# A change to a kernel

A Trainium2 kernel in raw Bass. Each change is traced through the code before it is run; then its result is given, and at the end why.

## The inputs

From the reference program:

~~~python
kernel_name = 'mk_adaln_ffn_d1_seqx_r8_1f7107'
~~~

The reference program's inputs, by name, type and shape:

~~~text
x: float32 [32, 32, 256]
itok_B_1_198: int32 [32]
L0_cond_weights: float32 [200, 32, 32]
L0_ffn_gate_w: float32 [256, 8]
L0_ffn_w1: float32 [8, 256, 1024]
L0_ffn_b1: float32 [8, 1024]
L0_ffn_w2: float32 [8, 1024, 256]
L0_ffn_b2: float32 [8, 256]
L0_ffn_wd: float32 [8, 256, 32]
L0_ffn_wu: float32 [8, 32, 256]
L0_ffn_sw1: float32 [256, 1024]
L0_ffn_sb1: float32 [1024]
L0_ffn_sw2: float32 [1024, 256]
L0_ffn_sb2: float32 [256]
L0_ffn_swd: float32 [256, 32]
L0_ffn_swu: float32 [32, 256]
~~~

## The kernel

This version passes the check below. Parts that the changes do not touch are left out, as marked.

~~~python
from contextlib import ExitStack
import concourse.bass as bass
from concourse import mybir
F32 = mybir.dt.float32
F32R = mybir.dt.float32r
BF16 = mybir.dt.bfloat16
I32 = mybir.dt.int32
U32 = mybir.dt.uint32
ALU = mybir.AluOpType
ACT = mybir.ActivationFunctionType
AX_X = mybir.AxisListType.X
P = 128
B, C, D = 32, 32, 256
T = B * C
NT = T // P
SPT = P // C
E, K = 8, 2
H = 4 * D
RANK = 32
CAP = int(T * 1.25 / E)
SLOTS = K * CAP
SHARED_SCALE = 0.2
KD = D // P
NF = H // P
HT = NF + 1
HALF = T // 2
HTILES = HALF // P
QUARTER = HALF // 2
QTILES = QUARTER // P
EARLY = HTILES + QTILES
LAST = E + 2
ROW = D + 4
VALUES = 5
ST = (SLOTS + P - 1) // P
ST_ROWS = [min(P, SLOTS - s * P) for s in range(ST)]
LEAST = K * T // E
TILES = [ST] * (E - 1) + [LEAST // P]
SCATTERS = sum(TILES)
CHUNKS = 4
LATE_LO = 1
FC = H // CHUNKS
FT = NF // CHUNKS
FEW = 2 * P + P // 4
STEP = P // 8
COUNT_AT = 4
MAP_AT = 2
TOKENS_AFTER = (3, 4, 5, 6)
ROWS_FROM = E // 2
STEPS_AT = (2, 4)
SIZES = [FEW - STEP * sum(r >= s for s in STEPS_AT) for r in range(E)]
WARM_UP = 6
ON_DVE, ON_ACT, ON_POOL = ((1, 0), (1, 1)), ((0, 3), (0, 2), (1, 3)), ((0, 1), (0, 0), (1, 2))
OUT_OF_REACH = -1.0e30
PAST_END = float(1 << 20)
N_BIAS1, N_SBIAS1 = E * NF, NF
N_BIAS = N_BIAS1 + N_SBIAS1
LOW = 3 * RANK
LOW_GATE = LOW + 2 * E
def build(nc, x, itok, cond_w, gate_w, w1, b1, w2, b2, wd, wu, sw1, sb1, sw2, sb2, swd, swu, out, slot_rows, cond_rows):
    with ExitStack() as ctx:
        def sb(name, shape, dt=F32):
            return ctx.enter_context(nc.sbuf_tensor(name, shape, dt))
        def bank(name):
            return ctx.enter_context(nc.psum_tensor(name, [P, 512], F32))
        def sem(name):
            return ctx.enter_context(nc.semaphore(name))
        hid_ps = [bank(f"hid_ps{i}") for i in range(3)]
        y_ps = [bank(f"y_ps{i}") for i in range(2)]
        turn_ps = [bank(f"turn_ps{i}") for i in range(2)]
        row_ps = bank("row_ps")
        ident = sb("ident", [P, P])
        before = sb("before", [P, P], BF16)
        ones = sb("ones", [P, P], BF16)
        rank_of = sb("rank_of", [P, NT, E])
        used = sb("used", [P, K, E])
        used_by = sb("used_by", [P, E])
        count16 = sb("count16", [P, K, E])
        tie = sb("tie", [P, E])
        is_more = sb("is_more", [P, E, E])
        rank_at = sb("rank_at", [P, E])
        has_rank = sb("has_rank", [P, E, E])
# ... lines 82 to 126 left out
        cond_g = sb("cond_g", [B, C * C])
        cond_diag = sb("cond_diag", [P, NT, P])
        token_row = sb("token_row", [P, NT, D])
        base = sb("base", [P, NT, D])
# ... lines 131 to 151 left out
        wu_s = [sb(f"wu_s{i}", [P, D], F32R) for i in range(2)]
        gelu_f = sb("gelu_f", [P, 3, HALF])
        scores = token_row[0:2 * E, :, :].rearrange("p t f -> p (t f)")[:, 0:T]
        xct_f = base[:, :, :].rearrange("p t f -> p (t f)").rearrange("p (k n) -> p k n", k=KD)
        cond_t = gelu_f[0:C, :, :].rearrange("p r n -> p (r n)")[:, 0:C * B]
        hid_h = sb("hid_h", [P, NF, HALF], F32R)
        hid_l = sb("hid_l", [P, NF, HALF], F32R)
        low_s = sb("low_s", [P, HALF], F32R)
        low_last = xct_h[:, 0, 0:QUARTER]
        itok_in = sem("itok_in")
        x_loaded = [sem(f"x_loaded{h}") for h in range(2)]
        gate_in = sem("gate_in")
        biases_in = sem("biases_in")
        w1_in = sem("w1_in")
        wd_in = sem("wd_in")
        w2_in = sem("w2_in")
        wu_in = sem("wu_in")
        cond_in = sem("cond_in")
        w1b_in = sem("w1b_in")
        slots_in = [sem(f"slots_in{i}") for i in range(2)]
        x_rows_out = [sem(f"x_rows_out{h}") for h in range(2)]
        spare_out = sem("spare_out")
        base_out = sem("base_out")
        combined = sem("combined")
        consts = sem("consts")
        ident_made = sem("ident_made")
        empty_made = sem("empty_made")
        diag_zero = sem("diag_zero")
        cond_turned = sem("cond_turned")
        diag_dve = sem("diag_dve")
        diag_act = sem("diag_act")
        diag_pool = sem("diag_pool")
        xct_made = sem("xct_made")
        xct_hi = sem("xct_hi")
        xct_lo = sem("xct_lo")
        xct_kept = sem("xct_kept")
        rows_made = sem("rows_made")
        rows_copied = sem("rows_copied")
        rows_zero = sem("rows_zero")
        warm_set = sem("warm_set")
        low_ready = sem("low_ready")
        gate_hi = sem("gate_hi")
        gate_lo = sem("gate_lo")
        logits_made = sem("logits_made")
        scores_copied = sem("scores_copied")
        bias_turned = sem("bias_turned")
        bias_ready = sem("bias_ready")
        route = sem("route")
        centred = sem("centred")
        expd_made = sem("expd_made")
        chosen_made = sem("chosen_made")
        pos_made = sem("pos_made")
        ranking = sem("ranking")
        used_copied = sem("used_copied")
        order_known = sem("order_known")
        rank_ready = sem("rank_ready")
        bias_picked = sem("bias_picked")
        bias_sorted = sem("bias_sorted")
        keyed_made = sem("keyed_made")
# ... lines 211 to 217 left out
        w2_hi = sem("w2_hi")
# ... lines 219 to 225 left out
        low_last_made = sem("low_last_made")
        y_made = sem("y_made")
        base_done = sem("base_done")
        sums_back = sem("sums_back")
        y_copied = sem("y_copied")
        y_turned = sem("y_turned")
        y_weighted = sem("y_weighted")
        slots_turned = sem("slots_turned")
        slots_hi = sem("slots_hi")
        slots_lo = sem("slots_lo")
        side_math = sem("side_math")
        sources_known = sem("sources_known")
        slots_sided = sem("slots_sided")
        x_v = x.rearrange("b c f -> (b c) f").rearrange("(t p) f -> p t f", p=P)
        out_v = out[0:T, :].rearrange("(t p) f -> p t f", p=P)
        spare_v = out[T:T + SLOTS, :].rearrange("(p j) f -> p j f", p=64)
        cond_v = cond_w.rearrange("s c d -> s (c d)")
        cond_dc = cond_g[:, :].rearrange("b (c d) -> b d c", c=C)
        diag_v = cond_t.rearrange("c (d t g) -> c g t d", d=C, g=SPT)
        sw1_v = sw1.rearrange("(k p) f -> p k f", p=P)
        swd_v = swd.rearrange("(k p) r -> p k r", p=P)
        sw2_v = sw2.rearrange("(t p) f -> p t f", p=P)
        x_rows = slot_rows.rearrange("a b -> (a b)")[0:T * D].rearrange("(t f) -> t f", f=D)
        x_rows_v = x_rows.rearrange("(t p) f -> p t f", p=P)
        w1_v = w1.rearrange("e (k p) f -> e p k f", p=P)
        w2_v = w2.rearrange("e (t p) f -> e p t f", p=P)
        wd_v = wd.rearrange("e (k p) r -> e p k r", p=P)
        def hid_count(u, j):
            return u * HT + (j + 1) - (1 if u == LAST else 0)
        def diag_part(half, g):
            d = slice(half * (C // 2), (half + 1) * (C // 2))
            return cond_diag[g * C:(g + 1) * C, :, g * C + d.start:g * C + d.stop], diag_v[:, g, :, d]
        def hid_before(v):
            return v * HT
        def wd_pair(v, par):
            if v > 0:
                return wd_h[par][:, :, :, :], wd_l[par][:, :, :, :]
            return [w[:, :, 0:LOW].rearrange("p k (g r) -> p k g r", g=3) for w in (low_gate_h, low_gate_l)]
        def made_count(u, j):
            if u == 1 and j == 0:
                return 2
            return hid_count(u, j) + (1 if u == 0 and j > 0 else 0)
        def hid_banks(u):
            if u == 0:
                six = [hid_ps[2], y_ps[1], y_ps[0], hid_ps[0], hid_ps[1], turn_ps[1]]
                return six + six[:HT - len(six)]
            if u == 1:
                return [row_ps] + [hid_ps[j % 3] for j in range(1, HT)]
            return turn_ps + hid_ps + turn_ps[:1] + hid_ps
        def hid_bank(u, j):
            return hid_banks(u)[j]
        def held_by(u, j):
            tiles = [i for i in range(1 if u == LAST else 0, j) if hid_banks(u)[i] is hid_banks(u)[j]]
            return tiles[-1] if tiles else None
        token_bank = [hid_bank(0, j) for j in TOKENS_AFTER]
        rows_bank = [y_ps[0], y_ps[1], row_ps]
        def rows_tiles(e):
            return [ST - 1] * (TILES[e] == ST) + list(range(ST - 1))
        TURNED_AT = 2
        def y_before(v):
            return EARLY + sum(KD if e < ROWS_FROM else TILES[e] for e in range(v - 2))
        block = ctx.enter_context(nc.Block())
        @block.sync
        def _(sp):
# ... lines 290 to 305 left out
            def load_second(v):
                sp.wait_ge(w2_lo, v * CHUNKS)
                sp.dma_start(w2_raw[:, :, :], w2_v[at_rank[v]] if v <= E else sw2_v).then_inc(w2_in, 16)
# ... lines 309 to 311 left out
            sp.dma_start(wd_raw[:, :, :], swd_v).then_inc(wd_in, 16)
            sp.wait_ge(cond_in, 16)
            sp.dma_start(x_in[:, HTILES:NT, :], x_v[:, HTILES:NT, :]).then_inc(x_loaded[1], 16)
            sp.dma_start(w1_raw[:, :, 0:H // 2], sw1_v[:, :, 0:H // 2]).then_inc(w1_in, 16)
# ... lines 316 to 321 left out
            for h in range(2):
                sp.wait_ge(rows_copied, (h + 1) * NT // 4)
                half = slice(h * HTILES, (h + 1) * HTILES)
                sp.dma_start(x_rows_v[:, half, :], token_row[:, half, :]).then_inc(x_rows_out[h], 16)
            load_first(1)
            load_second(1)
# ... lines 328 to 348 left out
        def _(pool):
            pool.memset(ident[:, :], 0.0).then_inc(ident_made, 1)
            pool.wait_ge(ident_made, 1)
            pool.affine_select(out=ident[:, :], in_=ident[:, :], compare_op=ALU.not_equal, fill=1.0, base=0,
                               pattern=[[-1, P]], channel_multiplier=1).then_inc(ident_made, 1)
            pool.memset(ones[:, :], 1.0).then_inc(consts, 1)
            pool.wait_ge(itok_in, 16)
            pool.indirect_dma_start(
                out=cond_g[:, :], out_offset=None, in_=cond_v,
                in_offset=bass.IndirectOffsetOnAxis(ap=itok_col[:, 0:1].bitcast(U32), axis=0)).then_inc(cond_in, 16)
            pool.memset(empty_row[:, :], 0.0).then_inc(empty_made, 1)
            pool.iota(rank_of[:, :, :], pattern=[[0, NT], [-1, E]], base=E, channel_multiplier=0,
                      allow_small_or_imprecise_dtypes=True).then_inc(consts, 1)
            pool.wait_ge(consts, 2)
            pool.affine_select(out=before[:, :], in_=ones[:, :], compare_op=ALU.is_gt, fill=0.0, base=0,
                               pattern=[[1, P]], channel_multiplier=-1).then_inc(consts, 1)
            pool.iota(place_number[:, :], pattern=[[1, P]], base=0, channel_multiplier=0,
                      allow_small_or_imprecise_dtypes=True).then_inc(consts, 1)
            pool.iota(tile_number[:, :, :, :], pattern=[[0, NT], [0, K], [1, ST]], base=0, channel_multiplier=0,
                      allow_small_or_imprecise_dtypes=True).then_inc(consts, 1)
            pool.iota(spare_row[:, :, :], pattern=[[0, E], [P, ST]], base=T + 1, channel_multiplier=1,
                      allow_small_or_imprecise_dtypes=True).then_inc(consts, 1)
            pool.iota(values[:, :, :, 0], pattern=[[0, NT], [0, K]], base=1, channel_multiplier=1,
                      allow_small_or_imprecise_dtypes=True).then_inc(consts, 1)
            pool.iota(values[:, :, :, 1], pattern=[[1, NT], [0, K]], base=0, channel_multiplier=0,
                      allow_small_or_imprecise_dtypes=True).then_inc(consts, 1)
            for i in range(2):
                pool.memset(slot_in[i][:, ST - 1, :], 0.0).then_inc(consts, 1)
            pool.iota(row_of[:, :, :], pattern=[[1, E], [0, E]], base=0, channel_multiplier=0,
                      allow_small_or_imprecise_dtypes=True).then_inc(consts, 1)
            pool.iota(col_of[:, :, :], pattern=[[0, E], [1, E]], base=0, channel_multiplier=0,
                      allow_small_or_imprecise_dtypes=True).then_inc(consts, 1)
            def wd_hi_part(v, par):
                if v >= 2:
                    pool.wait_ge(hid_made, hid_before(v))
                pool.wait_ge(wd_in, 16 * (v + 1))
                pool.tensor_copy(wd_pair(v, par)[0], wd_raw[:, :, :].unsqueeze(2).to_broadcast(
                    [P, KD, 3, RANK])).then_inc(wd_hi, 1)
            def wu_hi_part(v, par):
                if v >= 2:
                    pool.wait_ge(y_made, y_before(v))
                pool.wait_ge(wu_in, 64 * (v + 1))
                pool.tensor_copy(wu_s[par][:, :], wu_raw[:, :]).then_inc(wu_hi, 1)
            def gather(e, par):
                if e >= 2:
                    pool.wait_ge(slots_turned, (e - 1) * KD)
                for s in range(TILES[e]):
                    n = ST_ROWS[s]
                    pool.indirect_dma_start(
                        out=slot_in[par][0:n, s, :], out_offset=None, in_=x_rows,
                        in_offset=bass.IndirectOffsetOnAxis(ap=slot_src[0:n, e, s:s + 1].bitcast(U32),
                                                            axis=0)).then_inc(slots_in[par], 16)
            def combine(e, par):
                pool.wait_ge(y_weighted, e * ST + 1)
                if e > 0:
                    pool.wait_ge(combined, e * (16 * ST))
                for i, s in enumerate(rows_tiles(e) if e >= ROWS_FROM else range(ST)):
                    n = ST_ROWS[s]
                    if i > 0:
                        pool.wait_ge(y_weighted, e * ST + i + 1)
                    pool.indirect_dma_start(
                        out=out, out_offset=bass.IndirectOffsetOnAxis(ap=slot_tok[0:n, e, s:s + 1].bitcast(U32), axis=0),
                        in_=y_row[0:n, s, :], in_offset=None,
                        compute_op=ALU.add).then_inc(combined, 16)
            wd_hi_part(0, 0)
            pool.wait_ge(wd_hi, 1)
            pool.wait_ge(diag_zero, 1)
            for i, (half, g) in enumerate(ON_POOL):
                pool.wait_ge(cond_turned, half + 1)
                pool.tensor_copy(*diag_part(half, g)).then_inc(diag_pool, 1)
                pool.wait_ge(diag_pool, i + 1)
            pool.wait_ge(w2_in, 16)
            for c in range(CHUNKS):
                pool.tensor_copy(w2_h[0][:, c * FT:(c + 1) * FT, :],
                                 w2_raw[:, c * FT:(c + 1) * FT, :]).then_inc(w2_hi, 1)
            wu_hi_part(0, 0)
            ranks = [0]
            def rank(ins):
                ranks[0] += 1
                ins.then_inc(ranking, 1)
                pool.wait_ge(ranking, ranks[0])
            def rank_experts():
                pool.wait_ge(used_copied, 1)
                pool.wait_ge(consts, 12)
                rank(pool.tensor_scalar(count16[:, :, :], used_raw[:, :, :], float(CAP), float(E), ALU.min, ALU.mult))
                rank(pool.tensor_tensor(tie[:, :], count16[:, 0, :], count16[:, 1, :], ALU.add))
                rank(pool.tensor_tensor(tie[:, :], tie[:, :], col_of[:, 0, :], ALU.subtract))
                rank(pool.tensor_tensor(is_more[:, :, :], tie[:, :].unsqueeze(1).to_broadcast([P, E, E]),
                                        tie[:, :].unsqueeze(2).to_broadcast([P, E, E]), ALU.subtract))
                rank(pool.tensor_scalar(is_more[:, :, :], is_more[:, :, :], 0.0, None, ALU.is_gt))
                rank(pool.tensor_tensor(is_more[:, :, 0:4], is_more[:, :, 0:4], is_more[:, :, 4:8], ALU.add))
                rank(pool.tensor_tensor(is_more[:, :, 0:2], is_more[:, :, 0:2], is_more[:, :, 2:4], ALU.add))
                rank(pool.tensor_tensor(rank_at[:, :], is_more[:, :, 0], is_more[:, :, 1], ALU.add))
                rank(pool.tensor_tensor(has_rank[:, :, :], rank_at[:, :].unsqueeze(1).to_broadcast([P, E, E]),
                                        row_of[:, :, :], ALU.subtract))
                rank(pool.tensor_scalar(has_rank[:, :, :], has_rank[:, :, :], 0.0, None, ALU.is_equal))
                rank(pool.tensor_tensor(is_more[:, :, :], has_rank[:, :, :], col_of[:, :, :], ALU.mult))
                rank(pool.tensor_tensor(is_more[:, :, 0:4], is_more[:, :, 0:4], is_more[:, :, 4:8], ALU.add))
                rank(pool.tensor_tensor(is_more[:, :, 0:2], is_more[:, :, 0:2], is_more[:, :, 2:4], ALU.add))
                rank(pool.tensor_tensor(tie[:, :], is_more[:, :, 0], is_more[:, :, 1], ALU.add))
                pool.tensor_copy(order[:, :], tie[:, :]).then_inc(order_known, 1)
                for i, s in enumerate(STEPS_AT):
                    ins = pool.tensor_scalar(steps_down[:, i, :], rank_at[:, :], float(s), float(STEP), ALU.is_ge, ALU.mult)
                ins.then_inc(rank_ready, 1)
# ... lines 453 to 461 left out
            def period(e, par):
                if e + 2 < E:
                    gather(e + 2, par)
                if e + 2 <= E:
                    wd_hi_part(e + 2, par)
                wu_hi_part(e + 2, par)
                if e == 1:
                    pool.wait_ge(base_out, 48)
                    pool.wait_ge(spare_out, 16)
                if e > 0:
                    combine(e - 1, 1 - par)
            for e in range(E):
                period(e, e % 2)
            combine(7, 1)
        @block.scalar
        def _(act):
            act.dma_start(bias_rows[0:N_BIAS1, :], b1.rearrange("e (t p) -> (e t) p", p=P)).then_inc(biases_in, 16)
            act.dma_start(bias_rows[N_BIAS1:N_BIAS1 + N_SBIAS1, :],
                          sb1.rearrange("(t p) -> t p", p=P)).then_inc(biases_in, 16)
            def w1_chunk(v, par, c):
                if c == 0:
                    act.wait_ge(w1_in, 16 * (v + 1))
                act.activation(w1_h[par][:, :, c * FC:(c + 1) * FC], w1_raw[:, :, c * FC:(c + 1) * FC],
                               ACT.Copy).then_inc(w1_hi, 1)
            def w2_chunk(v, par, c):
                if c == 0:
                    act.wait_ge(w2_in, 16 * (v + 1))
                    if v >= 2:
                        act.wait_ge(y_made, y_before(v))
                act.activation(w2_h[par][:, c * FT:(c + 1) * FT, :], w2_raw[:, c * FT:(c + 1) * FT, :],
                               ACT.Copy).then_inc(w2_hi, 1)
            act.wait_ge(warm_set, 1)
            act.activation(warm_act[:, :], warm_act[:, :], ACT.Gelu)
            act.wait_ge(gate_in, 16)
            act.activation(low_gate_h[:, :, LOW:LOW + E], gate_raw[:, :, :], ACT.Copy).then_inc(gate_hi, 1)
            act.wait_ge(diag_zero, 1)
            for half, g in ON_ACT:
                act.wait_ge(cond_turned, half + 1)
                act.activation(*diag_part(half, g), ACT.Copy).then_inc(diag_act, 1)
            act.wait_ge(bias_turned, 1)
            act.activation(bias_t[:, :], row_ps[:, 0:N_BIAS], ACT.Copy).then_inc(bias_ready, 1)
            def xct_hi_half(h):
                for k in range(KD):
                    act.wait_ge(xct_made, h * KD + k + 1)
                    src = hid_ps[k] if h == 0 else turn_ps[k]
                    act.activation(xct_h[:, k, h * HALF:(h + 1) * HALF], src[:, :], ACT.Copy).then_inc(xct_hi, 1)
            def copy_rows(b):
                act.wait_ge(rows_made, b + 1)
                act.activation(token_row[:, 2 * b:2 * b + 2, :],
                               token_bank[b][:, :].rearrange("p (t f) -> p t f", t=2), ACT.Copy).then_inc(rows_copied, 1)
            def keep_xct(h):
                for k in range(KD):
                    act.wait_ge(xct_lo, h * KD + k + 1)
                    src = hid_ps[k] if h == 0 else turn_ps[k]
                    act.activation(xct_f[:, k, h * HALF:(h + 1) * HALF], src[:, :], ACT.Copy).then_inc(xct_kept, 1)
            xct_hi_half(0)
            xct_hi_half(1)
            for c in range(CHUNKS // 2):
                w1_chunk(0, 0, c)
            keep_xct(1)
            def gelu_tile(u, j, n, bias):
                act.wait_ge(hid_made, made_count(u, j))
                if u == 1 and j == 0:
                    act.wait_ge(y_made, HTILES)
                if u == 0 and j < 3:
                    pass
                else:
                    act.wait_ge(hid_split, hid_count(u, j) - 3)
# ... lines 530 to 536 left out
            def slots_hi_part():
                for k in range(KD):
                    act.activation(xs_h[:, k, :], turn_ps[k][:, 0:SLOTS], ACT.Copy).then_inc(slots_hi, 1)
            shared_bias = lambda f: bias_t[:, N_BIAS1 + f:N_BIAS1 + f + 1]
            for j in range(HT):
# ... lines 542 to 547 left out
                if j == COUNT_AT:
                    act.wait_ge(pos_made, 1)
                    act.activation(used_raw[:, :, :], turn_ps[0][:, NT * K * E:(NT + 1) * K * E].rearrange(
                        "p (k e) -> p k e", k=K), ACT.Copy).then_inc(used_copied, 1)
            for b in range(NT // 2):
                copy_rows(b)
            act.wait_ge(centred, 1)
            act.activation(expd[:, :, :], expd[:, :, :], ACT.Exp).then_inc(expd_made, 1)
            act.activation(warm_act[:, :], warm_act[:, :], ACT.Gelu)
            last_cols = slice(QUARTER, 2 * QUARTER)
            act.wait_ge(rows_made, NT // 2)
            act.activation(base[2 * RANK:LOW, NT - 1, :], row_ps[2 * RANK:LOW, last_cols], ACT.Gelu)
# ... lines 560 to 570 left out
            def period(e, par):
# ... lines 572 to 580 left out
                for m in range(KD if e < ROWS_FROM else 0):
                    act.wait_ge(y_made, y_before(e + 2) + (m + 1))
                    act.activation(y_t[:, m, :], y_ps[m][:, 0:SLOTS], ACT.Copy).then_inc(y_copied, 1)
            for e in range(E):
                period(e, e % 2)
# ... lines 586 to 588 left out
        def _(dve):
            dve.memset(warm_act[:, :], 0.0).then_inc(warm_set, 1)
            dve.memset(wu_raw[LOW:P, :], 0.0).then_inc(rows_zero, 1)
            dve.memset(cond_diag[:, :, :], 0.0).then_inc(diag_zero, 1)
            dve.memset(less_high[:, :], 0.0)
            dve.memset(low_s[LOW:P, :].bitcast(F32), 0.0).then_inc(low_ready, 1)
# ... lines 595 to 598 left out
            def w1_chunk(c, par, v):
                dve.wait_ge(w1_hi, v * CHUNKS + c + 1)
                cols = slice(c * FC, (c + 1) * FC)
                dve.tensor_tensor(w1_l[par][:, :, cols], w1_raw[:, :, cols], w1_h[par][:, :, cols].bitcast(F32),
                                  ALU.subtract).then_inc(w1_lo, 1)
            def w2_chunk(c, par, v):
                dve.wait_ge(w2_hi, v * CHUNKS + c + 1)
                rows = slice(c * FT, (c + 1) * FT)
                dve.tensor_tensor(w2_l[par][:, rows, :], w2_raw[:, rows, :], w2_h[par][:, rows, :].bitcast(F32),
                                  ALU.subtract).then_inc(w2_lo, 1)
            def wd_part(par, v):
                dve.wait_ge(wd_hi, v + 1)
                hi, lo = wd_pair(v, par)
                dve.tensor_tensor(lo, wd_raw[:, :, :].unsqueeze(2).to_broadcast([P, KD, 3, RANK]), hi.bitcast(F32),
                                  ALU.subtract).then_inc(wd_lo, 1)
            def wu_part(par, v):
                dve.wait_ge(wu_hi, v + 1)
                dve.wait_ge(low_ready, 2)
                dve.scalar_tensor_tensor(out=wu_s[par][:, :], in0=wu_s[par][:, :].bitcast(F32), scalar=less_high[:, 0:1],
                                         in1=wu_raw[:, :], op0=ALU.mult, op1=ALU.add).then_inc(wu_lo, 1)
            def split_tile(u, j, n):
                dve.wait_ge(hid_gelu, hid_count(u, j))
                if j == 0:
                    lo = slice(2 * RANK, 3 * RANK)
                    dve.tensor_tensor(low_s[lo, 0:n], gelu_f[lo, 0, 0:n], low_s[lo, 0:n].bitcast(F32),
                                      ALU.subtract).then_inc(hid_split, 1)
                else:
                    dve.tensor_tensor(hid_l[:, j - 1, 0:n], gelu_f[:, j % 3, 0:n], hid_h[:, j - 1, 0:n].bitcast(F32),
                                      ALU.subtract).then_inc(hid_split, 1)
            dve.wait_ge(cond_in, 16)
            for half in range(2):
                d = slice(half * (C // 2), (half + 1) * (C // 2))
                dve.transpose(cond_t[:, d.start * B:d.stop * B], cond_dc[:, d, :]).then_inc(cond_turned, 1)
            dve.wait_ge(cond_turned, 2)
            for half, g in ON_DVE:
                dve.tensor_copy(*diag_part(half, g)).then_inc(diag_dve, 1)
            dve.wait_ge(gate_in, 16)
            dve.wait_ge(gate_hi, 1)
            dve.memset(low_gate_l[:, :, LOW:LOW_GATE].bitcast(F32), 0.0)
            dve.tensor_tensor(low_gate_h[:, :, LOW + E:LOW_GATE], gate_raw[:, :, :],
                              low_gate_h[:, :, LOW:LOW + E].bitcast(F32), ALU.subtract).then_inc(gate_lo, 1)
            wd_part(0, 0)
            def xct_lo_half(h):
                for k in range(KD):
                    dve.wait_ge(xct_hi, h * KD + k + 1)
                    src = hid_ps[k] if h == 0 else turn_ps[k]
                    cols = slice(h * HALF, (h + 1) * HALF)
                    dve.tensor_tensor(xct_l[:, k, cols], src[:, :], xct_h[:, k, cols].bitcast(F32),
                                      ALU.subtract).then_inc(xct_lo, 1)
            def copy_scores(h):
                dve.wait_ge(hid_made, made_count(h, 0))
                dve.tensor_copy(scores[:, h * HALF:(h + 1) * HALF], hid_bank(h, 0)[LOW:LOW_GATE, :]).then_inc(scores_copied, 1)
            xct_lo_half(0)
            xct_lo_half(1)
            w1_chunk(0, 0, 0)
            copy_scores(0)
            copy_scores(1)
            w1_chunk(1, 0, 0)
            split_tile(0, 0, HALF)
            steps = [0]
            def step(ins):
                steps[0] += 1
                ins.then_inc(route, 1)
                dve.wait_ge(route, steps[0])
            def over_e(ap):
                return ap.unsqueeze(2).to_broadcast([P, NT, E])
            dve.wait_ge(logits_made, 1)
            step(dve.tensor_reduce(logits[:, :, :], turn_ps[0][:, 0:NT * 2 * E].rearrange(
                "p (t part e) -> p t e part", t=NT, part=2), AX_X, ALU.add))
            def choose(k):
                scores_k = logits if k == 0 else second
                if k == 0:
                    dve.wait_ge(consts, 12)
                else:
                    step(dve.scalar_tensor_tensor(out=second[:, :, :], in0=chosen[:, :, 0, :], scalar=OUT_OF_REACH,
                                                  in1=logits[:, :, :], op0=ALU.mult, op1=ALU.add))
                step(dve.tensor_reduce(top[k][:, :], scores_k[:, :, :], AX_X, ALU.max))
                step(dve.tensor_tensor(is_top[:, :, :], scores_k[:, :, :], over_e(top[k][:, :]), ALU.is_equal))
                step(dve.tensor_tensor(is_top[:, :, :], is_top[:, :, :], rank_of[:, :, :], ALU.mult))
                step(dve.tensor_reduce(best[:, :], is_top[:, :, :], AX_X, ALU.max))
                step(dve.tensor_tensor(chosen[:, :, k, :], rank_of[:, :, :], over_e(best[:, :]), ALU.is_equal))
            def centre():
                dve.tensor_tensor(expd[:, :, 0:E], logits[:, :, :], over_e(top[0][:, :]), ALU.subtract)
                dve.tensor_tensor(expd[:, :, E], top[1][:, :], top[0][:, :], ALU.subtract).then_inc(centred, 1)
            def make_values():
                dve.wait_ge(expd_made, 1)
                step(dve.tensor_reduce(denom[:, :], expd[:, :, 0:E], AX_X, ALU.add))
                step(dve.reciprocal(weight[:, :, 0], denom[:, :]))
                step(dve.tensor_tensor(weight[:, :, 1], expd[:, :, E], weight[:, :, 0], ALU.mult))
                step(dve.tensor_copy(values[:, :, :, 2], weight[:, :, :]))
                step(dve.tensor_tensor(weight_rest[:, :, :], weight[:, :, :], values[:, :, :, 2], ALU.subtract))
                step(dve.tensor_copy(values[:, :, :, 3], weight_rest[:, :, :]))
                step(dve.tensor_tensor(values[:, :, :, 4], weight_rest[:, :, :], values[:, :, :, 3], ALU.subtract))
# ... lines 692 to 710 left out
            def compare_places(k):
                dve.tensor_tensor(at_place[:, :, k, :], place_of[:, :, k:k + 1].to_broadcast([P, NT, P]),
                                  place_number[:, :].unsqueeze(1).to_broadcast([P, NT, P]),
                                  ALU.is_equal).then_inc(at_place_made, 1)
# ... lines 715 to 727 left out
            def value_tokens():
                for k in range(K):
                    dve.tensor_tensor(key_values[k][:, :, :, :],
                                      keyed[:, :, k, :, :].rearrange("p t e s -> p t (e s)").unsqueeze(2).to_broadcast(
                                          [P, NT, VALUES, E * ST]),
                                      values[:, :, k, :].unsqueeze(3).to_broadcast([P, NT, VALUES, E * ST]),
                                      ALU.mult).then_inc(keyed_made, 1)
                step(dve.tensor_tensor(used_by[:, :], used[:, 0, :], used[:, 1, :], ALU.add))
                for i in range(len(STEPS_AT)):
                    step(dve.tensor_tensor(used_by[:, :], used_by[:, :], steps_down[:, i, :], ALU.add))
                dve.tensor_reduce(most_used[:, :], used_by[:, :], AX_X, ALU.max).then_inc(used_known, 1)
            picks = cond_diag[:, :, :].rearrange("p t n -> p (t n)")[:, 0:E * NF * E].rearrange("p (r f e) -> p r f e", r=E, f=NF)
            def pick_biases():
                dve.tensor_tensor(picks, bias_t[:, 0:N_BIAS1].rearrange("p (e f) -> p f e", e=E).unsqueeze(1).to_broadcast(
                    [P, E, NF, E]), has_rank[:, :, :].unsqueeze(2).to_broadcast([P, E, NF, E]), ALU.mult).then_inc(bias_picked, 1)
            def sort_biases():
                dve.wait_ge(bias_picked, 1)
                dve.tensor_reduce(bias_s[:, :, :], picks, AX_X, ALU.add).then_inc(bias_sorted, 1)
# ... lines 746 to 763 left out
            def shared_row(t):
                dve.wait_ge(y_made, t + 1)
                dve.scalar_tensor_tensor(out=base[:, t, :], in0=y_ps[t % 2][:, 0:D], scalar=SHARED_SCALE,
                                         in1=x_in[:, t, :], op0=ALU.mult, op1=ALU.add).then_inc(base_done, 1)
            def slots_lo_part(e):
                for k in range(KD):
                    dve.wait_ge(slots_hi, e * KD + (k + 1))
                    dve.tensor_tensor(xs_l[:, k, :], turn_ps[k][:, 0:SLOTS], xs_h[:, k, :].bitcast(F32),
                                      ALU.subtract).then_inc(slots_lo, 1)
            def weigh_rows(e, par):
                if e > 0:
                    dve.wait_ge(combined, e * (16 * ST))
                dve.wait_ge(slots_sided, 1)
                for s in range(ST):
                    n = ST_ROWS[s]
                    dve.wait_ge(y_turned, e * ST + (1 if s == 0 else ST))
                    src = y_ps[0][0:n, 0:D] if s == 0 else row_ps[0:n, (s - 1) * D:s * D]
                    dve.tensor_scalar(y_row[0:n, s, :], src, slot_w[0:n, e, s:s + 1], None,
                                      ALU.mult).then_inc(y_weighted, 1)
            def weigh_made(e):
                dve.wait_ge(combined, e * (16 * ST))
                dve.wait_ge(slots_sided, 1)
                for i, s in enumerate(rows_tiles(e)):
                    n = ST_ROWS[s]
                    dve.wait_ge(y_made, y_before(e + 2) + (i + 1))
                    dve.tensor_scalar(y_row[0:n, s, :], rows_bank[s][0:n, 0:D], slot_w[0:n, e, s:s + 1], None,
                                      ALU.mult).then_inc(y_weighted, 1)
# ... lines 791 to 835 left out
            def low_of_last():
                dve.wait_ge(low_last_gelu, 1)
                lo = slice(2 * RANK, LOW)
                dve.tensor_tensor(low_last[lo, :], base[lo, NT - 1, :], low_last[lo, :].bitcast(F32),
                                  ALU.subtract).then_inc(low_last_made, 1)
                dve.memset(low_last[LOW:P, :].bitcast(F32), 0.0).then_inc(low_ready, 1)
                dve.wait_ge(low_ready, 3)
                dve.memset(low_last[LOW:LOW + 2, :].bitcast(F32), 1.0).then_inc(low_last_made, 1)
            def period(e, par, rows=True):
                for j in range(HT):
                    split_tile(e + 2, j, SLOTS)
# ... lines 847 to 861 left out
                            wd_part(par, e + 2)
                        wu_part(par, e + 2)
                        if e < E - 1:
                            slots_lo_part(e + 1)
                for c in range(CHUNKS - LATE_LO):
                    w2_chunk(c, par, e + 2)
            period(0, 0, rows=False)
            for e in range(1, E):
                period(e, e % 2)
            def last_row(t):
                dve.wait_ge(y_made, y_before(LAST) + (t - EARLY + 1))
                dve.wait_ge(sums_back, 16)
                dve.scalar_tensor_tensor(out=base[:, t, :], in0=y_ps[t % 2][:, 0:D], scalar=SHARED_SCALE,
                                         in1=base[:, t, :], op0=ALU.mult, op1=ALU.add).then_inc(base_done, 1)
            weigh_made(E - 1)
            for j in range(1, HT):
                split_tile(LAST, j, QUARTER)
                if j == 2:
                    w2_chunk(CHUNKS - 1, 1, E + 1)
            for t in range(EARLY, NT):
                last_row(t)
        @block.tensor
        def _(pe):
            def three(out_ap, l_h, l_l, r_h, r_l, start, stop):
                pe.matmul(out_ap, l_h, r_h, start=start, stop=False)
                pe.matmul(out_ap, l_h, r_l, start=False, stop=False)
                return pe.matmul(out_ap, l_l, r_h, start=False, stop=stop)
            pe.wait_ge(consts, 1)
            with pe.Fori(0, WARM_UP) as _:
                for _ in range(16):
                    pe.matmul(y_ps[0][:, 0:P], ones[:, :], ones[:, :], start=True, stop=True)
            pe.wait_ge(ident_made, 2)
            pe.wait_ge(biases_in, 32)
            pe.transpose(row_ps[:, 0:N_BIAS], bias_rows[0:N_BIAS, :], ident[0:N_BIAS, 0:N_BIAS]).then_inc(bias_turned, 1)
            for h in range(2):
                pe.wait_ge(diag_dve, len(ON_DVE))
                pe.wait_ge(diag_act, len(ON_ACT))
                pe.wait_ge(diag_pool, len(ON_POOL))
                pe.wait_ge(x_loaded[h], 16)
                for k in range(KD):
                    dst = hid_ps[k] if h == 0 else turn_ps[k]
                    for t in range(HTILES):
                        ins = pe.matmul(dst[:, t * P:(t + 1) * P], x_in[:, h * HTILES + t, k * P:(k + 1) * P],
                                        cond_diag[:, h * HTILES + t, :], start=True, stop=True)
                    ins.then_inc(xct_made, 1)
            def make_rows(b):
                pe.wait_ge(xct_kept, 2 * KD)
                pe.wait_ge(hid_gelu, hid_count(0, TOKENS_AFTER[b]))
                for t in (2 * b, 2 * b + 1):
                    for k in range(KD):
                        ins = pe.transpose(token_bank[b][:, (t % 2) * D + k * P:(t % 2) * D + (k + 1) * P],
                                           xct_f[:, k, t * P:(t + 1) * P], ident[:, :])
                ins.then_inc(rows_made, 1)
            def gate_tokens():
                pe.wait_ge(scores_copied, 2)
                pe.wait_ge(xct_kept, 1)
                for t in range(NT):
                    ins = pe.transpose(turn_ps[0][:, t * 2 * E:(t + 1) * 2 * E], scores[:, t * P:(t + 1) * P],
                                       ident[0:2 * E, 0:2 * E])
                ins.then_inc(logits_made, 1)
            pe.wait_ge(bias_ready, 1)
            def count_before():
                pe.wait_ge(chosen_made, 1)
                flat = chosen[:, :, :, :].rearrange("p t k e -> p (t k e)")
                w = K * E
                for s in range(NT, 0, -1):
                    pe.matmul(turn_ps[0][:, s * w:(NT + 1) * w], ones[:, :], flat[:, 0:(NT + 1 - s) * w],
                              start=(s == NT), stop=False, skip_group_check=True)
                ins = pe.matmul(turn_ps[0][:, 0:NT * w], before[:, :], flat, start=False, stop=True,
                                skip_group_check=True)
                ins.then_inc(pos_made, 1)
            def hidden(u, j, par, v, x_h, x_l, cols, n):
# ... lines 934 to 955 left out
            def shared_out(h, t):
# ... lines 957 to 962 left out
                elif n == 0:
                    pe.wait_ge(hid_gelu, hid_count(0, HT - 1))
                dst = y_ps[n % 2][:, 0:D]
                cols = slice(t * P, (t + 1) * P)
                pe.matmul(dst, low_s[:, cols], wu_s[0][:, :], start=True, stop=False)
                for f in range(NF):
                    if n == 0 and f % FT == 0:
# ... lines 970 to 975 left out
            def expert_out(e, m, par, size):
                v = e + 1
                if m == 0:
# ... lines 979 to 982 left out
                    else:
                        pe.wait_ge(y_weighted, e * ST)
                dst = y_ps[m][:, 0:size]
                cols = slice(m * P, (m + 1) * P)
                pe.wait_ge(hid_split, hid_count(e + 2, 0))
                pe.matmul(dst, wu_s[par][:, cols], low_s[:, 0:size], start=True, stop=False)
                for f in range(NF):
                    if m == 0:
# ... lines 991 to 994 left out
            def rows_out(e, par, size):
# ... lines 996 to 1001 left out
                if TILES[e] == ST and ST - 1 not in tiles:
                    pe.matmul(rows_bank[ST - 1][0:ST_ROWS[ST - 1], 0:D], low_s[:, (ST - 1) * P:SLOTS], wu_s[par][:, :],
                              start=True, stop=True).then_inc(y_made, 1)
                for s in tiles:
                    n = min(P, size - s * P)
                    dst = rows_bank[s][0:n, 0:D]
                    cols = slice(s * P, s * P + n)
                    pe.matmul(dst, low_s[:, cols], wu_s[par][:, :], start=True, stop=False)
                    for f in range(NF):
                        if s == tiles[0]:
# ... lines 1012 to 1015 left out
            def turn_slots(e, par, tiles):
# ... lines 1017 to 1022 left out
                for k in range(KD):
                    if e > 0:
                        pe.wait_ge(hid_gelu, hid_count(e + 1, max(j for j in range(HT) if hid_bank(e + 1, j) is turn_ps[k])))
                    for s in range(tiles):
                        ins = pe.transpose(turn_ps[k][:, s * P:(s + 1) * P], slot_in[par][:, s, k * P:(k + 1) * P],
                                           ident[:, :])
                    ins.then_inc(slots_turned, 1)
            def turn_results(e):
# ... lines 1031 to 1033 left out
                for m in range(KD):
                    if m > 0:
                        pe.wait_ge(y_copied, e * KD + (m + 1))
                    for s in range(ST):
                        n = ST_ROWS[s]
                        dst = (y_ps[0][0:n, m * P:(m + 1) * P] if s == 0
                               else row_ps[0:n, (s - 1) * D + m * P:(s - 1) * D + (m + 1) * P])
                        ins = pe.transpose(dst, y_t[:, m, s * P:s * P + n], ident[:, :])
                        if m == KD - 1:
                            ins.then_inc(y_turned, 1)
            def map_slots():
                pe.wait_ge(keyed_made, K)
                for k in range(K):
                    pe.wait_ge(at_place_made, k + 1)
                    for t in range(NT):
                        ins = pe.matmul(turn_ps[1][:, 0:VALUES * E * ST], at_place[:, t, k, :],
                                        key_values[k][:, t, :, :].rearrange("p v g -> p (v g)"),
                                        start=(k == 0 and t == 0), stop=(k == K - 1 and t == NT - 1))
                ins.then_inc(map_made, 1)
            half_cols = [slice(h * HALF, (h + 1) * HALF) for h in range(2)]
            first_cols = [slice(0, HALF), slice(HALF, HALF + QUARTER)]
            hidden(0, 0, 0, 0, xct_h, xct_l, half_cols[0], HALF)
            hidden(1, 0, 0, 0, xct_h, xct_l, half_cols[1], HALF)
# ... lines 1057 to 1077 left out
            def last_quarter():
                for j in range(1, HT):
                    hidden(LAST, j, 1, E + 1, xct_h, xct_l, slice(HALF + QUARTER, T), QUARTER)
                pe.wait_ge(w2_lo, (E + 2) * CHUNKS)
                pe.wait_ge(wu_lo, E + 2)
                pe.wait_ge(y_weighted, SCATTERS)
                pe.wait_ge(low_last_made, 2)
                for t in range(QTILES):
                    dst = y_ps[(EARLY + t) % 2][:, 0:D]
                    cols = slice(t * P, (t + 1) * P)
                    pe.matmul(dst, low_last[:, cols], wu_s[1][:, :], start=True, stop=False)
                    for f in range(NF):
                        if t == 0:
# ... lines 1091 to 1094 left out
            def experts(sizes):
                for e, size in enumerate(sizes):
                    other = (e + 1) % 2
                    pe.wait_ge(slots_lo, (e + 1) * KD)
                    for j in range(HT):
                        hidden(e + 2, j, other, e + 1, xs_h, xs_l, slice(0, size), size)
                        if 0 < e <= ROWS_FROM and j == TURNED_AT:
                            turn_results(e - 1)
# ... lines 1103 to 1116 left out
_INS = ["x", "itok_B_1_198", "L0_cond_weights", "L0_ffn_gate_w", "L0_ffn_w1", "L0_ffn_b1", "L0_ffn_w2", "L0_ffn_b2",
        "L0_ffn_wd", "L0_ffn_wu", "L0_ffn_sw1", "L0_ffn_sb1", "L0_ffn_sw2", "L0_ffn_sb2", "L0_ffn_swd", "L0_ffn_swu"]
def kernel(**inputs):
# ... lines 1120 to 1124 left out
    for name in _INS:
        a = np.ascontiguousarray(inputs[name])
        arrays[f"in_{name}"] = a
        args.append(nc.dram_tensor(f"in_{name}", a.shape, mybir.dt.from_np(a.dtype), kind="ExternalInput").ap())
    out = nc.dram_tensor("out_rows", (T + SLOTS, D), F32, kind="ExternalOutput").ap()
    slot_rows = nc.dram_tensor("slot_rows", (E * SLOTS, ROW), F32, kind="Internal").ap()
    cond_rows = nc.dram_tensor("cond_rows", (B, C * C), F32, kind="Internal").ap()
    build(nc, *args, out, slot_rows, cond_rows)
    r = run_bass_kernel_spmd(nc, [arrays], core_ids=[0])
    return r.results[0]["out_rows"][0:T].reshape(B, C, D)
~~~

## The check

Each version is built for the chip and then run in the instruction-level simulator with its race detector on. The run must end, and the outputs must be finite and agree with the reference within bounds. A version can fail by a data race, a semaphore race, a deadlock, NaN or inf, wrong values, a read of memory that it has not written, or a refusal by the build. The simulator fills memory that was never written with NaN and refuses most reads of bytes that still belong to an earlier tile.

## Change 1, to the kernel above

~~~diff
--- before.py
+++ after.py
@@ -48,8 +48,10 @@
 ROWS_FROM = E // 2
 STEPS_AT = (2, 4)
 SIZES = [FEW - STEP * sum(r >= s for s in STEPS_AT) for r in range(E)]
-WARM_UP = 6
-ON_DVE, ON_ACT, ON_POOL = ((1, 0), (1, 1)), ((0, 3), (0, 2), (1, 3)), ((0, 1), (0, 0), (1, 2))
+WARM_UP = 4
+WARM_ON = 8
+TURN_D = C // 2
+ON_ACT, ON_POOL = (3, 2), (1, 0)
 OUT_OF_REACH = -1.0e30
 PAST_END = float(1 << 20)
 N_BIAS1, N_SBIAS1 = E * NF, NF
@@ -178,6 +180,7 @@
         empty_made = sem("empty_made")
         diag_zero = sem("diag_zero")
         cond_turned = sem("cond_turned")
+        cond_spread = sem("cond_spread")
         diag_dve = sem("diag_dve")
         diag_act = sem("diag_act")
         diag_pool = sem("diag_pool")
@@ -252,9 +255,8 @@
         wd_v = wd.rearrange("e (k p) r -> e p k r", p=P)
         def hid_count(u, j):
             return u * HT + (j + 1) - (1 if u == LAST else 0)
-        def diag_part(half, g):
-            d = slice(half * (C // 2), (half + 1) * (C // 2))
-            return cond_diag[g * C:(g + 1) * C, :, g * C + d.start:g * C + d.stop], diag_v[:, g, :, d]
+        def diag_part(g):
+            return cond_diag[g * C:(g + 1) * C, :, g * C:g * C + TURN_D], diag_v[:, g, :, 0:TURN_D]
         def hid_before(v):
             return v * HT
         def wd_pair(v, par):
@@ -413,9 +415,9 @@
             wd_hi_part(0, 0)
             pool.wait_ge(wd_hi, 1)
             pool.wait_ge(diag_zero, 1)
-            for i, (half, g) in enumerate(ON_POOL):
-                pool.wait_ge(cond_turned, half + 1)
-                pool.tensor_copy(*diag_part(half, g)).then_inc(diag_pool, 1)
+            pool.wait_ge(cond_turned, 1)
+            for i, g in enumerate(ON_POOL):
+                pool.tensor_copy(*diag_part(g)).then_inc(diag_pool, 1)
                 pool.wait_ge(diag_pool, i + 1)
             pool.wait_ge(w2_in, 16)
             for c in range(CHUNKS):
@@ -495,9 +497,9 @@
             act.wait_ge(gate_in, 16)
             act.activation(low_gate_h[:, :, LOW:LOW + E], gate_raw[:, :, :], ACT.Copy).then_inc(gate_hi, 1)
             act.wait_ge(diag_zero, 1)
-            for half, g in ON_ACT:
-                act.wait_ge(cond_turned, half + 1)
-                act.activation(*diag_part(half, g), ACT.Copy).then_inc(diag_act, 1)
+            act.wait_ge(cond_turned, 1)
+            for g in ON_ACT:
+                act.activation(*diag_part(g), ACT.Copy).then_inc(diag_act, 1)
             act.wait_ge(bias_turned, 1)
             act.activation(bias_t[:, :], row_ps[:, 0:N_BIAS], ACT.Copy).then_inc(bias_ready, 1)
             def xct_hi_half(h):
@@ -626,12 +628,12 @@
                     dve.tensor_tensor(hid_l[:, j - 1, 0:n], gelu_f[:, j % 3, 0:n], hid_h[:, j - 1, 0:n].bitcast(F32),
                                       ALU.subtract).then_inc(hid_split, 1)
             dve.wait_ge(cond_in, 16)
-            for half in range(2):
-                d = slice(half * (C // 2), (half + 1) * (C // 2))
-                dve.transpose(cond_t[:, d.start * B:d.stop * B], cond_dc[:, d, :]).then_inc(cond_turned, 1)
-            dve.wait_ge(cond_turned, 2)
-            for half, g in ON_DVE:
-                dve.tensor_copy(*diag_part(half, g)).then_inc(diag_dve, 1)
+            dve.transpose(cond_t[:, 0:TURN_D * B], cond_dc[:, 0:TURN_D, :]).then_inc(cond_turned, 1)
+            dve.wait_ge(cond_spread, 1)
+            spread = y_ps[1][0:C, :].rearrange("c (d t g) -> c g t d", t=NT, g=SPT)
+            for g in range(SPT):
+                dve.tensor_copy(cond_diag[g * C:(g + 1) * C, :, g * C + TURN_D:(g + 1) * C],
+                                spread[:, g, :, :]).then_inc(diag_dve, 1)
             dve.wait_ge(gate_in, 16)
             dve.wait_ge(gate_hi, 1)
             dve.memset(low_gate_l[:, :, LOW:LOW_GATE].bitcast(F32), 0.0)
@@ -888,13 +890,19 @@
                 return pe.matmul(out_ap, l_l, r_h, start=False, stop=stop)
             pe.wait_ge(consts, 1)
             with pe.Fori(0, WARM_UP) as _:
-                for _ in range(16):
+                for _ in range(10):
                     pe.matmul(y_ps[0][:, 0:P], ones[:, :], ones[:, :], start=True, stop=True)
             pe.wait_ge(ident_made, 2)
+            pe.wait_ge(cond_in, 16)
+            for d in range(TURN_D, C):
+                ins = pe.transpose(y_ps[1][0:C, (d - TURN_D) * B:(d - TURN_D + 1) * B], cond_dc[:, d, :], ident[0:B, 0:B])
+            ins.then_inc(cond_spread, 1)
             pe.wait_ge(biases_in, 32)
             pe.transpose(row_ps[:, 0:N_BIAS], bias_rows[0:N_BIAS, :], ident[0:N_BIAS, 0:N_BIAS]).then_inc(bias_turned, 1)
+            for _ in range(WARM_ON):
+                pe.matmul(y_ps[0][:, 0:P], ones[:, :], ones[:, :], start=True, stop=True)
             for h in range(2):
-                pe.wait_ge(diag_dve, len(ON_DVE))
+                pe.wait_ge(diag_dve, SPT)
                 pe.wait_ge(diag_act, len(ON_ACT))
                 pe.wait_ge(diag_pool, len(ON_POOL))
                 pe.wait_ge(x_loaded[h], 16)
~~~

### Trace

1. The hunks, in order.
 - Constants: `WARM_UP` 6→4, new `WARM_ON = 8` and `TURN_D = 16`. `ON_DVE` goes. `ON_ACT = (3, 2)` and `ON_POOL = (1, 0)` become group lists.
 - New semaphore `cond_spread`.
 - `diag_part(g)` covers only d 0..15 of group g in `cond_diag` and `cond_t`.
 - Pool: one wait on `cond_turned`, two copies, `diag_pool` ends at 2.
 - ACT: one wait on `cond_turned`, two copies, `diag_act` ends at 2.
 - DVE: one transpose of `cond_dc[:, 0:16, :]`, then a wait on `cond_spread`, then four copies from PSUM `y_ps[1]` into `cond_diag`. `diag_dve` ends at 4. The wait `cond_turned >= 2` goes.
 - PE: 10 matmuls per warm-up trip, a wait on `cond_in`, 16 transposes into `y_ps[1][0:32, :]`, 8 more warm matmuls into `y_ps[0]`, and a wait `diag_dve >= SPT`.

2. Does the new split cover all of the diagonal? The old parts were (half, g) for two halves and four groups, eight in all. Now d 0..15 comes from ACT for g=3,2 and from Pool for g=1,0. d 16..31 comes from `for g in range(SPT)` on DVE, with columns `g*C + TURN_D:(g + 1)*C`. For g=0 that is columns 16..31 of partitions 0..31; for g=3 it is columns 112..127 of partitions 96..127. Eight disjoint blocks, complete.

3. Is the layout in `y_ps[1]` the one `spread` reads? PE writes columns `(d - 16)*32 .. +32` from `cond_dc[:, d, :]`, whose entry [b, c] is `cond_g[b, c*32 + d]`. The transpose gives row c, column (d-16)*32 + b.
 - d=16 fills columns 0..31, d=23 fills 224..255, d=31 fills 480..511. The full 512-column fp32 bank is written, on partitions 0..31.
 - `"c (d t g) -> c g t d"` with t=8, g=4 leaves d=16, and b = 4t + g. `diag_v` decodes b in the same way for `cond_t`. Example: d=17, t=2, g=3 reads column 32+11=43, which is b=11; it goes to `cond_diag[96 + c, 2, 96 + 17]`, and batch 11 is tile 2, group 3. Correct.
 - On the lower half, DVE writes `cond_t[:, 0:512]`, and `diag_v[:, g, :, 0:16]` reads at most d=15, column 15*32+31=511. No unwritten column is read.

4. Are the operands legal? The transpose input is fp32 [32, 32] with element step 32 along the partition, the identity is `ident[0:32, 0:32]`, and the output is fp32 in PSUM. The DVE copy has one PSUM input at partition 0, [32, 8, 16] with steps 4 and 32, and an SBUF output at partitions 32g of the same shape. Partition steps occur only in dim 0. A single PSUM input breaks no VectorE rule, and the two-SBUF-input quadrant hang cannot apply.

5. Do sixteen `start` transposes in one bank spoil one another? The Trainium skill's PSUM page says `first_mm` clears bits and not data, and that packed transposes are fine because nothing accumulates. Each column range is written once. The data survive.

6. Is what PE reads ready? `ident_made >= 2` covers the affine_select. `pe.wait_ge(cond_in, 16)` covers the full count of the only printed DMA on that semaphore, the gather into `cond_g`. No printed line writes `cond_g` afterwards. `ones` is covered by `consts >= 1`: Pool's first increment of it is on that memset.

7. Can PE and DVE meet in a bank? The last transpose (d=31) carries `cond_spread`; TensorE completes matmuls in order, so all sixteen have landed before DVE reads. While DVE reads `y_ps[1]`, PE writes `row_ps`, then `y_ps[0]` with `WARM_ON`, then stops at `diag_dve >= 4`. The next user of `y_ps[1]` is `hid_banks(0)[1]`, after that wait. ACT reads `row_ps` after `bias_turned`, and PE does not write that bank there. No conflict before the wait, and afterwards the DVE reads are over.

8. Does `y_ps[0]` stay safe? The warm matmuls in the loop (4 trips of 10) and the 8 later ones are all PE writes with start. The next use of the bank is `hid_banks(0)[2]`, also by PE first. Nobody reads the warm values.

9. The removed wait: what did `dve.wait_ge(cond_turned, 2)` order? First, the DVE copies' reads of `cond_t`; DVE no longer reads it there. Second, it proved that the earlier `dve.memset(cond_diag[:, :, :], 0.0)` had completed before DVE wrote the same bytes.
 - What proves it now? `cond_in` comes from Pool and `cond_spread` from PE; neither chain printed includes a wait on DVE. Between them stand `memset(less_high)`, `memset(low_s)`, four unseen lines and the transpose.
 - VectorE is strict FIFO; the warning on the Trainium skill's VectorE page concerns read-after-write, and it names one intervening DVE op as removing the staleness. Here at least three DVE ops intervene, and this is write-after-write.
 - The code itself does put a wait between such writes: `low_last[LOW:P]` is zeroed, then `wait_ge(low_ready, 3)`, then rows are rewritten. A second `low_ready` increment must be among the unprinted lines, since `wu_part` waits for 2; whether a wait sits there cannot be seen. The unseen lines decide whether a semaphore covers it, and the printed facts show in-order execution with ops between.

10. ACT and Pool against the memset: both keep `wait_ge(diag_zero, 1)`. Against the transpose: `cond_turned >= 1` is met by the single increment. No printed wait still asks for 2.

11. Reuse of `cond_t`, which lies in `gelu_f`: ACT's gelu writes come after `hid_made`, hence after PE's `diag_act >= 2` and `diag_pool >= 2`. Pool's two increments and ACT's two match these lengths. The DVE write there was seen by ACT through `cond_turned`.

12. Can the new waits form a cycle? DVE waits for PE's transposes. PE waits for `consts`, `ident_made` and `cond_in`, all from Pool, whose printed path to the gather needs only `itok_in`. Pool later waits for `wd_in`, `diag_zero` and `cond_turned`; the DVE increments come before DVE's wait on `cond_spread`. SP's x load waits on `cond_in` only. No cycle. The `diag_dve` count reaches 4 = `SPT`.

13. Numerics: the fp32 transpose passes values through an identity, as the code does for token rows and logits. `cond_diag` keeps zeros off the diagonal blocks.

14. Weighing. Layout, counts, banks and the lifetime of `cond_t` close on printed lines. The riskiest new access is DVE's copy from `y_ps[1]`, closed by `ins.then_inc(cond_spread, 1)` and `dve.wait_ge(cond_spread, 1)`. The residual risk is a race report for the DVE memset against the DVE copies of `cond_diag`. A pass is expected.

Verdict before the run: it passes the check (chance of passing: 86 in 100).

### Result

The version passed the check. It also gave the right result on a Trainium2 chip.

## Why change 1 passed

A near version failed with a data race:

~~~text
RaceCondition: Serialization hazard (Pool instruction with Q7 core 0 writing SBUF partitions 32-47 then Pool instruction with Q7 core 2 writing SBUF partitions 32-47): the earlier instruction is Pool instruction #23 and engine Pool is only synchronized with Pool instructions through #22 when the current instruction issues; two Q7 cores both reading, or both writing, the same 16 SBUF partitions at the same time can corrupt data and hang the Pool engine (seen on trn2 hardware). Make the Pool engine wait for the earlier instruction's completion before it issues the current one.
Earlier instruction:
[cut]
~~~

From that version to this one:

~~~diff
--- before.py
+++ after.py
@@ -417,6 +417,7 @@
             pool.wait_ge(diag_zero, 1)
             pool.wait_ge(cond_turned, 1)
-            for g in ON_POOL:
+            for i, g in enumerate(ON_POOL):
                 pool.tensor_copy(*diag_part(g)).then_inc(diag_pool, 1)
+                pool.wait_ge(diag_pool, i + 1)
             pool.wait_ge(w2_in, 16)
             for c in range(CHUNKS):
~~~

The easiest place to break was Pool's pair of diagonal copies. With `ON_POOL = (1, 0)` the g=1 copy comes first and writes partitions 32-63 of `cond_diag`. Its operand starts at 32, so core 0 handles 32-47. The g=0 copy writes partitions 0-31 and does not overlap it. The next printed Pool copies, into `w2_h[0]`, start at partition 0, so there core 2 handles 32-47.

The near version's message names exactly this shape: core 0, then core 2, both writing 32-47, with Pool synchronized only through #22 and the earlier instruction being #23. It does not name the operands. The likely pair is the g=1 copy and the first `w2_h` chunk. The bytes differ; the hazard is two cores on the same 16 partitions.

The rule comes from the message. The Trainium skill adds that consecutive Pool instructions are no barrier between Q7 cores.

`pool.wait_ge(diag_pool, i + 1)` inside the loop makes Pool wait for the g=1 copy (value 1) and the g=0 copy (value 2). On the other side, `pool.wait_ge(wd_hi, 1)` orders the earlier full-height copy before g=1. `pool.wait_ge(w2_in, 16)` waits for a DMA and proves nothing about Pool's copies. The starting kernel had the same per-copy wait.

The new PSUM path holds through `cond_spread`, incremented on the last transpose and awaited by DVE.

The trace in hindsight. The forecast was right. Steps 2, 3 and 7 carry it: coverage, layout and the order on `y_ps[1]`. The trace nevertheless left out the risk that broke the near version: steps 1 and 11 count Pool's two increments, step 10 checks only its waits on DVE, and no step asks which Q7 cores serve partitions 32-63 or mentions the per-copy wait. Step 9's doubt, the DVE zeroing of `cond_diag` against DVE's later copies, is settled for this version: the checker reported no race, and the chip run gave the right result. Whether a wait in the left-out DVE lines covers it remains unseen; that step rested partly on those lines.

To carry over. When Pool copies on different start partitions are regrouped or reordered, map each to its Q7 cores from the operand's start, and check that Pool waits for each one's completion before a later Pool instruction serves those 16 partitions with another core in the same direction (both reading, or both writing).
